# A change to a kernel

A Trainium2 kernel in raw Bass. Each change is traced through the code before it is run; then its result is given, and at the end why.

## The inputs

From the reference program:

~~~python
kernel_name = 'mk_early_fusion_d4_tok_img768_r4_2c52f2'
~~~

The reference program's inputs, by name, type and shape:

~~~text
x: float32 [16, 3, 84, 84]
txt: float32 [16, 77, 192]
L0_tok_conv_w: float32 [192, 3, 16, 16]
L0_tok_conv_b: float32 [192]
L0_tok_pos_table: float32 [1024, 192]
L0_attn_W_qkv: float32 [576, 192]
L0_attn_b_qkv: float32 [576]
L0_ffn_ln1_g: float32 [192]
L0_ffn_ln1_b: float32 [192]
L0_ffn_qkv_w: float32 [192, 576]
L0_ffn_qkv_b: float32 [576]
L0_ffn_proj_w: float32 [192, 192]
L0_ffn_proj_b: float32 [192]
L0_ffn_ln2_g: float32 [192]
L0_ffn_ln2_b: float32 [192]
L0_ffn_gate_w: float32 [192, 8]
L0_ffn_w1: float32 [8, 192, 768]
L0_ffn_b1: float32 [8, 768]
L0_ffn_w2: float32 [8, 768, 192]
L0_ffn_b2: float32 [8, 192]
L1_attn_qkv_w: float32 [576, 192]
L1_attn_qkv_b: float32 [576]
L1_attn_ln_g: float32 [192]
L1_attn_ln_b: float32 [192]
L1_ffn_ln_gamma: float32 [192]
L1_ffn_ln_beta: float32 [192]
L1_ffn_router_w: float32 [192, 8]
L1_ffn_w1: float32 [8, 192, 768]
L1_ffn_w2: float32 [8, 768, 192]
L2_attn_W_q_lin: float32 [192, 192]
L2_attn_b_q_lin: float32 [192]
L2_attn_W_k_lin: float32 [192, 192]
L2_attn_b_k_lin: float32 [192]
L2_attn_W_v_lin: float32 [192, 192]
L2_attn_b_v_lin: float32 [192]
L2_attn_W_q_loc: float32 [192, 192]
L2_attn_b_q_loc: float32 [192]
L2_attn_W_k_loc: float32 [192, 192]
L2_attn_b_k_loc: float32 [192]
L2_attn_W_v_loc: float32 [192, 192]
L2_attn_b_v_loc: float32 [192]
L2_attn_W_out: float32 [192, 192]
L2_attn_b_out: float32 [192]
L2_attn_W_g1: float32 [576, 192]
L2_attn_b_g1: float32 [192]
L2_attn_W_g2: float32 [192, 192]
L2_attn_b_g2: float32 [192]
L2_attn_gamma1: float32 [192]
L2_attn_beta1: float32 [192]
L2_ffn_P: float32 [8, 192, 16]
L2_ffn_C: float32 [8, 64, 16]
L2_ffn_W1: float32 [8, 64, 16, 32]
L2_ffn_b1: float32 [8, 64, 32]
L2_ffn_W2: float32 [8, 64, 32, 16]
L2_ffn_b2: float32 [8, 64, 16]
L2_ffn_G1: float32 [128, 64]
L2_ffn_g1b: float32 [64]
L2_ffn_G2: float32 [64, 192]
L2_ffn_g2b: float32 [192]
L3_attn_w_attn: float32 [192, 576]
L3_attn_w_proj: float32 [192, 192]
L3_attn_b_proj: float32 [192]
L3_ffn_gate_weight: float32 [16, 192]
L3_ffn_Wg: float32 [16, 768, 192]
L3_ffn_Wu: float32 [16, 768, 192]
L3_ffn_Wd: float32 [16, 192, 768]
L3_ffn_Ws_g: float32 [384, 192]
L3_ffn_Ws_u: float32 [384, 192]
L3_ffn_Ws_d: float32 [192, 384]
~~~

## The kernel

This version passes the check below. Parts that the changes do not touch are left out, as marked.

~~~python
from contextlib import ExitStack
import concourse.bass as bass
from concourse import mybir
B = 16
L = 102
NP = 25
D = 192
C = 2
K = D // C
H = 12
HD = D // H
RG = 4
HT = H // RG
HP = 32
T = B * L
CONV_K = 6
# ... lines 17 to 22 stand in the diff
FM = F // 128
NS = 8
NR = 16
# ... lines 26 to 28 left out
PAIRS = ((1, 1), (1, 2), (2, 1), (2, 2), (1, 3), (3, 1), (2, 3), (3, 2))
# ... lines 30 to 45 left out
ds = bass.ds
PACKS = {
# ... lines 48 to 58 left out
    "l3f": [("choose", K, C * 2 * 2 * E3), ("behind", 2 * E3, 1), ("ws_g", K, C * FS), ("ws_u", K, C * FS),
            ("ws_d", 128, SM * D)],
    "l3a": [("wq", K, C * HT * 128), ("wk", K, C * HT * 128), ("wv", K, C * D), ("causal", L, L),
# ... lines 62 to 69 left out
LATE = ("l3a", "l3f")
# ... lines 71 to 83 left out
class Steps:
    def __init__(self, eng, sem, before=0):
        self.eng, self.sem, self.before, self.n = eng, sem, before, 0
    def done(self, ins):
        ins.then_inc(self.sem, 1)
        self.n += 1
    def wait(self):
        self.eng.wait_ge(self.sem, self.before + self.n)
# ... lines 92 to 94 left out
    for _ in range(n):
        pe.matmul(bank, halves[:, 0:128], halves[:, :], start=True, stop=True)
class Memory:
    def __init__(self, nc, g, stack, phase):
        self.nc, self.stack, self.phase = nc, stack, phase
# ... lines 100 to 104 left out
        for sem in self.used:
# ... lines 106 to 108 left out
    def sb(self, name, shape, dt=F32):
        return self.stack.enter_context(self.nc.sbuf_tensor(f"{self.phase}_{name}", shape, dt))
    def sem(self, name):
        handle = self.nc.alloc_semaphore(f"{self.phase}_{name}", self.bank[len(self.used)])
        self.used.append(handle)
        return handle
def embed(nc, g, dram):
    with ExitStack() as stack:
# ... lines 117 to 127 left out
        block = stack.enter_context(nc.Block())
        @block.sync
        def _(sp):
            sp.dma_start(pack[:, :], dram["pack_tok"]).then_inc(loaded, 16)
            sp.dma_start(g["h"][NP:L, 0:B, :], dram["txt"].rearrange("b t d -> t b d")).then_inc(txt_loaded, 16)
            for name in PACKS:
                if name not in ("tok",) + LATE:
                    sp.dma_start(g["pack_" + name][:, :], dram["pack_" + name]).then_inc(g["packs_loaded"], 16)
            for q in range(G):
                sp.wait_ge(emb_ready, q + 1)
                for j in range(GB):
                    sp.dma_start(g["h"][0:NP, q * GB + j, :], emb[j * NP:(j + 1) * NP, q, :]).then_inc(moved, 16)
            sp.wait_ge(moved, 16 * B)
            sp.wait_ge(txt_loaded, 16)
# ... lines 142 to 150 stand in the diff
            for q in range(G):
                for k in range(CONV_K):
                    last = pe.matmul(ps[0:GB * NP, 0, q, 0:D], x[:, k, q * GB * NP:(q + 1) * GB * NP], w[:, k, :],
                                     start=(k == 0), stop=(k == CONV_K - 1))
                last.then_inc(emb_ps, 1)
        @block.vector
        def _(dve):
            dve.wait_ge(loaded, 16)
            dve.tensor_tensor(bias[:, :], f.at("pos"), f.at("conv_b"), ALU.add).then_inc(bias_ready, 1)
            dve.wait_ge(bias_ready, 1)
            for q in range(G):
                dve.wait_ge(emb_ps, q + 1)
                dve.tensor_tensor(emb[:, q, :], ps[0:GB * NP, 0, q, 0:D], bias[:, :], ALU.add).then_inc(emb_ready, 1)
class Norm:
    def __init__(self, m, g, name, per_iter=1):
        self.stats = m.sb(name + "_stats", [L, 2, 6])
        self.moments = m.sb(name + "_moments", [L, 2, 2])
        self.shifted = m.sb(name + "_shifted", [L, 2])
        self.rstd = m.sb(name + "_rstd", [L, 2])
# ... lines 170 to 176 stand in the diff
        dve.memset(self.pause[:, :], 0.0)
        for j in range(2):
# ... lines 179 to 184 stand in the diff
    def pool(self, pool, i):
        pool.wait_ge(self.var_ready, i + 1)
        pool.tensor_tensor(self.rstd[:, :], self.shifted[:, :], self.neg_half, ALU.pow).then_inc(self.rstd_ready, 1)
def retention(nc, g):
# ... lines 189 to 192 left out
    with ExitStack() as stack:
# ... lines 194 to 209 left out
        block = stack.enter_context(nc.Block())
# ... lines 211 to 277 left out
        def _(act):
            def turned(q, a):
                act.wait_ge(xT_ps, 2 * q + a + 1)
                act.activation(xT[:, q % 2, :, 2 * a:2 * a + 2, :].rearrange("p c b n -> p c (b n)"),
                               pair_bank(0, K)[:, 0:C * 2 * L].rearrange("p (c n) -> p c n", c=C), ACT.Copy)\
                   .then_inc(xT_ready, 1)
            def projected(q, side, dst, bias):
                act.wait_ge(qk_ps, 2 * q + side + 1)
                for co in range(C):
                    last = act.activation(dst[:, co, :, :].rearrange("p b n -> p (b n)"), qk_bank(side, co),
                                          ACT.Identity, bias=bias[:, co:co + 1])
                if side:
                    last.then_inc(qk_ready, 1)
            for a in range(2):
                turned(0, a)
            for q in range(G):
                projected(q, 0, qT, w.at("bq"))
                if q + 1 < G:
                    turned(q + 1, 0)
                projected(q, 1, kT, w.at("bk"))
                if q + 1 < G:
                    turned(q + 1, 1)
        @block.gpsimd
        def _(pool):
            for q in range(G):
                pool.wait_ge(var_ready, q + 1)
                pool.tensor_tensor(rstd[:, :], shifted[:, :], g["const"].at("neg_half16")[:, 0:GB], ALU.pow)\
                    .then_inc(rstd_ready, 1)
        @block.vector
        def _(dve):
            steps = Batch(dve, dve_steps)
            def normalise(q):
# ... lines 310 to 317 left out
                for b in range(GB):
                    dve.tensor_scalar(z[:, q % 2, b, :], h[:, GB * q + b, :], moments[:, q % 2, b, 0:1],
                                      rstd[:, b:b + 1], ALU.subtract, ALU.mult).then_inc(z_ready, 1)
# ... lines 321 to 328 left out
            def decayed(q):
                dve.wait_ge(s_ps, q + 1)
                dve.tensor_tensor(sT[:, :, :], pair_bank(2, L)[:, 0:NG].rearrange("p (b n) -> p b n", b=GB),
                                  w.at("decay").unsqueeze(1).broadcast_to([L, GB, L]), ALU.mult).then_inc(s_ready, 1)
            normalise(0)
            normalise(1)
            for q in range(G):
# ... lines 336 to 339 left out
                decayed(q)
                if q + 2 < G:
# ... lines 342 to 348 stand in the diff
    ps, h, x = g["ps"], g["h"], g.get("x")
    two_norms = residual != "plain"
    keep = residual == "keep"
    ahead = 2
    earlier = g["earlier_moves"][experts] if experts else 0
    back = [g["rows_z"], x] if experts else []
    freed = 2
    with ExitStack() as stack:
        m = Memory(nc, g, stack, phase)
        norm = Norm(m, g, "norm")
        norm2 = Norm(m, g, "norm2") if two_norms else None
# ... lines 360 to 363 left out
        if conv:
# ... lines 365 to 374 left out
        if mask:
            mask_bf = m.sb("mask_bf", [L, HT, L], BF16)
            ident_bf = m.sb("ident_bf", [L, L], BF16)
        if project:
            oT = m.sb("oT", [K, 2, C, L])
            y = m.sb("y", [L, 2, D])
        dve_steps, const_ready = m.sem("dve_steps"), m.sem("const_ready")
        enter_steps, k_ready = m.sem("enter_steps"), m.sem("k_ready")
# ... lines 383 to 386 left out
        s_ps, below_ready, p_ready = m.sem("s_ps"), m.sem("below_ready"), m.sem("p_ready")
        pT_ps, pT_ready, o_ps, o_ready = m.sem("pT_ps"), m.sem("pT_ready"), m.sem("o_ps"), m.sem("o_ready")
# ... lines 389 to 394 stand in the diff
            raw_loaded, parts_ready, parts_stored = m.sem("raw_loaded"), m.sem("parts_ready"), m.sem("parts_stored")
            raw = g["pack_l0f"][:, 0:NM * 32]
            parts = [g["pack_l1a"][:, n * NM * 16:(n + 1) * NM * 16].bitcast(BF16) for n in range(2)]
            parts.append(g["pack_l0a"][:, 0:NM * 16].bitcast(BF16))
        block = stack.enter_context(nc.Block())
# ... lines 400 to 412 left out
        def _(pe):
# ... lines 414 to 443 left out
            def scores(n, j):
                if not conv:
# ... lines 446 to 449 left out
                if conv:
# ... lines 451 to 453 left out
                if mask:
# ... lines 455 to 457 left out
                qs, ks = (q2, k2) if conv else (qT, kT)
                for t in range(HT):
                    for r in range(RG):
                        rows = slice(HP * r, HP * (r + 1))
                        last = pe.matmul(ps[0:L, j, r, t * L:(t + 1) * L], qs[rows, j, t, :], ks[rows, j, t, :],
                                         start=not mask, stop=True, skip_group_check=bool(mask))
# ... lines 464 to 483 left out
            fill(pe, g, ps[:, 0, 0, :], 24 if experts else 12)
# ... lines 485 to 489 left out
            pe.wait_ge(const_ready, 3 if mask else 1)
            scores(0, 0)
            turn(0, 0)
            with pe.Fori(0, B // 2) as i:
                for j in range(2):
# ... lines 495 to 500 left out
                    if project:
                        out_transposes(i, j)
                    values(i + 1, j)
                    if project:
# ... lines 505 to 507 left out
        def _(act):
            def xT_copies(n, j):
                act.wait_ge(xT_ps, 2 * n + j + 1)
                if two_norms:
                    for c in range(C):
                        last = act.activation(xT[:, j, c, :], zT_at(j)[:, c * L:(c + 1) * L], ACT.Identity,
                                              scale=w.at("g")[:, c:c + 1], bias=w.at("b")[:, c:c + 1])
                        if keep:
                            last = act.activation(g["xT_all"][:, c, ds(2 * n + j, 1), :],
# ... lines 517 to 521 left out
            def qk_copies(n, j):
                act.wait_ge(qkv_ps, 2 * n + j + 1)
                for bank, dst, bias in ((0, qT, "bq"), (1, kT, "bk")) if conv else ((0, qT, "bq"),):
                    if bias in w.where:
                        for t in range(HT):
                            last = act.activation(dst[:, j, t, :], ps[:, j, bank, t * L:(t + 1) * L],
                                                  ACT.Identity, bias=w.at(bias)[:, t:t + 1])
                    else:
                        last = act.activation(dst[:, j, :, :].rearrange("p t n -> p (t n)"),
# ... lines 531 to 547 left out
            if conv:
                act.wait_ge(const_ready, 1)
# ... lines 550 to 553 left out
            with act.Fori(0, B // 2) as i:
                for j in range(2):
                    head_oT_copies(i, j)
                    xT_copies(i + 1, j)
                    exponentials(i + j, 1 - j)
                    if project:
# ... lines 560 to 565 stand in the diff
                def relay(n):
                    sp.wait_ge(g["gathered"][n % 4], 16 * 8 * earlier + 16 * 4 * (n // 4 + 1))
                    sp.sem_inc(rows_back, 1)
                if keep:
                    sp.dma_start(raw, dram["sub_up"]).then_inc(raw_loaded, 16)
                for n in range(3):
                    relay(n)
                if keep:
                    for n in range(3):
                        sp.wait_ge(parts_ready, 2 * n + 1)
# ... lines 576 to 582 stand in the diff
        def _(pool):
            def take_rows_back(n):
                for b in range(2 * n, 2 * n + 2):
                    for k in range(2):
                        pool.indirect_dma_start(back[k][:, b, :], None, g["ys"],
# ... lines 588 to 590 left out
            if experts:
                take_rows_back(0)
            pool.memset(v[:, :, :, 0:HD + 1], 1.0)
            pool.memset(v[:, :, :, HD + 1:HP], 0.0).then_inc(const_ready, 1)
            for n in range(ahead):
                if experts:
                    take_rows_back(n + 1)
                norm.pool(pool, n)
                if two_norms:
                    norm2.pool(pool, n)
# ... lines 601 to 609 left out
            if experts:
                for i in range(B // 2):
                    if i + 3 < B // 2:
                        take_rows_back(i + 3)
                    norm.pool(pool, i + ahead)
                    norm2.pool(pool, i + ahead)
            else:
                with pool.Fori(0, B // 2) as i:
                    norm.pool(pool, i + ahead)
                    if two_norms:
                        norm2.pool(pool, i + ahead)
        @block.vector
        def _(dve):
            if mask:
                for t in range(HT):
                    last = dve.tensor_copy(mask_bf[:, t, :], w.at(mask))
                last.then_inc(const_ready, 1)
# ... lines 627 to 653 stand in the diff
                dve.wait_ge(qkv_ps, 2 * n + j + 1)
                if not conv:
# ... lines 656 to 668 left out
                if conv:
                    dve.wait_ge(qk_ready, 2 * n + j + 1)
                    for a, src, dst, own_w, side_w in ((0, qT, q2, 0, 1), (1, kT, k2, 2, 3)):
                        mix = w.at("mix")
                        dve.tensor_scalar(side[:, j, a, :, :], src[:, j, :, :], mix[:, side_w:side_w + 1], None,
                                          ALU.mult)
                        steps.done(dve.tensor_scalar(dst[:, j, :, :], src[:, j, :, :], mix[:, own_w:own_w + 1],
                                                     None, ALU.mult))
                    steps.wait()
                    for a, dst in ((0, q2), (1, k2)):
                        left = dve.tensor_tensor(dst[:, j, :, 1:L], dst[:, j, :, 1:L], side[:, j, a, :, 0:L - 1],
                                                 ALU.add)
                    left.then_inc(left_added, 1)
                    dve.wait_ge(left_added, 2 * n + j + 1)
                    for a, dst in ((0, q2), (1, k2)):
# ... lines 684 to 696 stand in the diff
                dve.tensor_reduce(peaks, banked(j), AX.X, ALU.max).then_inc(top_ready, 1)
                dve.wait_ge(top_ready, 2 * n + j + 1)
                dve.tensor_tensor(p[:, j, :, :, :], banked(j), peaks.unsqueeze(3).broadcast_to([L, RG, HT, L]),
                                  ALU.subtract).then_inc(below_ready, 1)
            def divide(i, j, steps):
# ... lines 702 to 706 left out
                into = g["o_all"][:, ds(2 * i + j, 1), :].squeeze(1) if keep else o[:, j, :]
                dve.tensor_tensor(into.rearrange("p (r t n) -> p t r n", r=RG, t=HT), heads[:, :, :, 0:HD],
                                  sums.unsqueeze(3).broadcast_to([L, HT, RG, HD]), ALU.mult).then_inc(o_ready, 1)
            def add_up(i, j, steps):
                tile = ds(2 * i + j, 1)
                if project:
# ... lines 713 to 719 left out
                if residual == "normed":
                    dve.tensor_tensor(x[:, tile, :], x[:, tile, :], add, ALU.add)
# ... lines 722 to 731 stand in the diff
                entering = Steps(dve, enter_steps, enter_own * i + entered)
# ... lines 733 to 743 stand in the diff
def gated_fusion(nc, g):
    w = g["l2a"]
    ident = g["const"].at("ident")
    ps, h, x, xT, o = g["ps"], g["h"], g["x"], g["xT_all"], g["o_all"]
    with ExitStack() as stack:
# ... lines 749 to 772 left out
        block = stack.enter_context(nc.Block())
# ... lines 774 to 784 left out
        def _(pe):
# ... lines 786 to 815 left out
            def mix_transposes(q):
# ... lines 817 to 819 left out
                for n in range(2):
                    for c in range(C):
                        for b in range(GB):
                            src = lin_o[:, q % 2, b, :] if n == 0 else o[:, q * GB + b, :]
                            last = pe.transpose(ps[0:K, 0, n * C + c, b * L:(b + 1) * L], src[:, c * K:(c + 1) * K],
# ... lines 825 to 923 left out
        def _(pool):
            pool.memset(lin_v[:, :, D:D + 1], 1.0).then_inc(ones_ready, 1)
        @block.vector
        def _(dve):
# ... lines 928 to 945 left out
            def lin_results(q):
# ... lines 947 to 956 left out
                for n in range(2):
                    last = dve.tensor_tensor(lin_o[:, q % 2, 2 * n:2 * n + 2, :], pair_at(1, 0, n),
                                             lin_d[:, 2 * n:2 * n + 2].unsqueeze(2).broadcast_to([L, 2, D]), ALU.mult)
# ... lines 960 to 968 left out
            def fuse(q):
                dve.wait_ge(gate_open, q + 1)
                steps.wait()
                steps.done(dve.tensor_tensor(diff[:, :, :], diff[:, :, :], gate[:, :, :], ALU.mult))
# ... lines 973 to 981 left out
            def add_up(q):
                dve.wait_ge(y_ps, q + 1)
                steps.wait()
                for n in range(2):
                    pair = slice(q * GB + 2 * n, q * GB + 2 * n + 2)
                    last = dve.tensor_tensor(h[:, pair, :], h[:, pair, :], pair_at(0, 2, n), ALU.add)
                last.then_inc(y_added, 1)
            dve.wait_ge(ones_ready, 1)
            for q in range(G + 1):
# ... lines 991 to 1002 left out
                if q:
                    fuse(q - 1)
# ... lines 1005 to 1011 stand in the diff
class Batch:
    def __init__(self, eng, sem):
        self.eng, self.sem, self.n = eng, sem, 0
    def done(self, ins):
        ins.then_inc(self.sem, 1)
        self.n += 1
    def wait(self):
        self.eng.wait_ge(self.sem, self.n)
def routed_experts(nc, g, dram, phase, pack, func, two_norms):
    w, const = g[pack], g["const"]
    ident, iota = const.at("ident"), const.at("iota")
    bias = "b2" in g["down_fields"][phase]
    ps, h, x = g["ps"], g["h"], g["x"]
    xs, ys = g["xs"], g["ys"]
    width = g["down_width"][phase]
    NE = B * E01
    with ExitStack() as stack:
        m = Memory(nc, g, stack, phase)
# ... lines 1030 to 1035 left out
        z = g["rows_z"]
# ... lines 1037 to 1044 left out
        share = g["share"]
        picked = m.sb("picked", [L, B, 2, E01])
        both = m.sb("both", [L, B, E01])
        before = [m.sb(f"before{n}", [L, 8 + B, E01]) for n in range(2)]
# ... lines 1049 to 1079 left out
        x_loaded, earlier = g["x_loaded"], g["earlier_moves"][phase]
# ... lines 1081 to 1089 left out
        block = stack.enter_context(nc.Block())
        def down_at(expert, name):
            start, cols = g["down_fields"][phase][name]
            return down[:, ds(expert, 1), start:start + cols].squeeze(1)
# ... lines 1094 to 1104 left out
        def _(sp):
            def load_up(i):
                if i >= 3:
                    sp.wait_ge(hid_ps, 2 * (i - 2))
                sp.dma_start(up[:, i % 3, :, :],
                             dram[phase + "_up"][ds(expert_of(sp, i), 1)].rearrange("e p (c n) -> p (e c) n", c=C))\
                  .then_inc(up_loaded[i % 3], 16)
            def store(i):
                sp.wait_ge(y_ready, i + 1)
                sp.dma_start(ys[i * 128:(i + 1) * 128, :], y[:, i % 2, :]).then_inc(stored[i % 2], 16)
            for e in range(E01):
                sp.dma_start(down[:, e, :], dram[phase + "_down"][e]).then_inc(down_loaded, 16)
            sp.wait_ge(z_ready, B)
            sp.dma_start(xs.rearrange("(b t) d -> t b d", b=B), z[:, 0:B, :]).then_inc(z_stored, 16)
            sp.wait_ge(owner_ready, 1)
            for i in range(3):
                load_up(i)
            for i in range(TILES):
                if i + 3 < TILES:
                    load_up(i + 3)
                if i:
                    store(i - 1)
            store(TILES - 1)
            for j in range(2):
                sp.wait_ge(stored[j], 16 * ((TILES + 1 - j) // 2))
        @block.gpsimd
        def _(pool):
            for n in range(1 + two_norms):
                pool.wait_ge(var_ready, n + 1)
                pool.tensor_tensor(rstd[:, :], shifted[:, :], neg_half, ALU.pow).then_inc(rstd_ready, 1)
            pool.wait_ge(z_stored, 16)
            pool.wait_ge(tokens_ready, 1)
            for i in range(TILES):
                if i >= 3:
                    pool.wait_ge(xtT_ps, i - 2)
                pool.indirect_dma_start(xt[:, i % 3, :], None, xs,
                                        bass.IndirectOffsetOnAxis(ap=tokens[:, i:i + 1], axis=0))\
                    .then_inc(x_loaded[i % 3], 16)
# ... lines 1143 to 1249 left out
        def _(dve):
            steps = Batch(dve, dve_steps)
            def normalise_all(n, src, dst, each):
                for b in range(B):
                    steps.done(dve.bn_stats(stats[:, b, :], src[:, b, :]))
# ... lines 1255 to 1260 left out
                for b in range(B):
                    each(dve.tensor_scalar(dst[:, b, :], src[:, b, :], moments[:, b, 0:1], rstd[:, b:b + 1],
                                           ALU.subtract, ALU.mult))
# ... lines 1264 to 1266 left out
            residual = x
            if two_norms:
                normalise_all(0, h, z0, steps.done)
                steps.wait()
                residual = z0
            normalise_all(int(two_norms), residual, z, lambda ins: ins.then_inc(z_ready, 1))
            steps.done(dve.tensor_tensor(h[:, 0:B, :], h[:, 0:B, :], residual[:, 0:B, :], ALU.add))
# ... lines 1274 to 1296 left out
            steps.done(dve.reciprocal(share[:, 0, 0:B], total[:, :]))
            steps.wait()
            steps.done(dve.tensor_tensor(share[:, 1, 0:B], share[:, 0, 0:B], ratio[:, :], ALU.mult))
# ... lines 1300 to 1306 left out
            steps.done(dve.tensor_scalar(held[:, :], before[0][:, 8 + B - 1, :], 1.0 / 128, None, ALU.mult))
# ... lines 1308 to 1319 left out
            steps.done(dve.scalar_tensor_tensor(rank[:, :, :],
                                                tiles_of[1][:, 3:3 + E01].unsqueeze(1).broadcast_to([L, B, E01]), 128.0,
                                                rank[:, :, :], ALU.mult, ALU.add))
# ... lines 1323 to 1332 left out
            for k in range(2):
                last = dve.tensor_tensor(where[:, :, k, :], picked[:, :, k, :], rank[:, :, :], ALU.mult)
# ... lines 1335 to 1349 left out
            dve.tensor_tensor(named[:, :, 0, :], at_tile[:, :, :],
                              const.at("sample").unsqueeze(2).broadcast_to([L, 2 * B, TILES]), ALU.mult)
            dve.tensor_scalar(named[:, :, 1, :], at_tile[:, :, :], const.at("token"), None, ALU.mult)\
# ... lines 1353 to 1360 left out
            dve.scalar_tensor_tensor(tokens[:, :], token_sums[:, 0:TILES], float(L), token_sums[:, TILES:2 * TILES],
                                     ALU.mult, ALU.add).then_inc(tokens_ready, 1)
            def rows_turned(i):
# ... lines 1364 to 1366 left out
                for c in range(C):
                    last = dve.tensor_scalar(xtT[:, i % 2, c, :], turned(i)[:, c * 128:(c + 1) * 128],
                                             w.at("g")[:, c:c + 1], w.at("b")[:, c:c + 1], ALU.mult, ALU.add)
# ... lines 1370 to 1391 left out
def sub_gates(nc, g, dram, sub, base):
# ... lines 1393 to 1398 left out
    with ExitStack() as stack:
# ... lines 1400 to 1413 left out
        share = m.sb("share", [L, GB * NS])
# ... lines 1415 to 1433 left out
        weights_loaded, spread_loaded, spread_ready = m.sem("weights_loaded"), m.sem("spread_loaded"), m.sem("spread_ready")
        spread_raw = wide[0:96, :, :, :, :].rearrange("p h b r k -> p (h b r k)")
        block = stack.enter_context(nc.Block())
# ... lines 1437 to 1449 left out
        def _(sp):
            if base == 0:
                sp.dma_start(spread_raw, dram["sub_spread"]).then_inc(spread_loaded, 16)
                for n, (p, q) in enumerate(PAIRS):
# ... lines 1454 to 1461 stand in the diff
                sp.wait_ge(z2_ready, (c + 1) * GB)
                there = slice(base + c * GB, base + (c + 1) * GB)
# ... lines 1464 to 1466 left out
                for n, (p, q) in enumerate(PAIRS):
# ... lines 1468 to 1473 left out
                        sp.dma_start(gs[32 * a:32 * (a + 1), n, :, cols, :],
                                     g_parts[32 * n:32 * (n + 1), c, a, :, :, :]).then_inc(gs_moved, 16)
# ... lines 1476 to 1482 stand in the diff
            pool.tensor_tensor(rstd[:, :], shifted[:, :], g["const"].at("neg_half16")[:, 0:HALF], ALU.pow)\
                .then_inc(rstd_ready, 1)
        @block.tensor
        def _(pe):
# ... lines 1487 to 1493 left out
            def project(n):
# ... lines 1495 to 1532 left out
            project(0)
            scores(0)
            project(1)
            for n in range(HALF):
# ... lines 1537 to 1540 left out
                if n + 2 < HALF:
                    project(n + 2)
# ... lines 1543 to 1631 left out
        def _(dve):
# ... lines 1633 to 1643 left out
            def normed(n):
                if n >= GB:
                    dve.wait_ge(xT_ps, n - GB + 1)
                dve.tensor_scalar(z[:, n % GB, :], h[:, base + n, :], moments[:, n, 0:1], rstd[:, n:n + 1],
                                  ALU.subtract, ALU.mult).then_inc(z_ready, 1)
# ... lines 1649 to 1671 left out
            def shares(c):
                dve.wait_ge(few_exp, c + 1)
                steps.done(dve.tensor_reduce(share[:, :], few[:, :, :], AX.X, ALU.add))
                steps.wait()
                steps.done(dve.reciprocal(share[:, :], share[:, :]))
# ... lines 1677 to 1679 left out
                elif base == 0:
                    dve.wait_ge(spread_ready, 1)
                for half in range(2):
                    mine = share[:, :].rearrange("p (b r h) -> p b r h", b=GB, h=2)[:, :, :, half:half + 1]
# ... lines 1684 to 1689 left out
            for n in range(HALF):
# ... lines 1691 to 1700 left out
                dve.tensor_scalar(minus[:, n % 2, :], best[:, :, 0], -1.0, None, ALU.mult).then_inc(minus_ready, 1)
# ... lines 1702 to 1719 left out
                dve.scalar_tensor_tensor(gate[:, n % 2, :, :], marked[:, :, 0:NM], MARK, expo[:, :, :],
                                         ALU.is_ge, ALU.mult).then_inc(gate_ready, 1)
# ... lines 1722 to 1728 left out
def sub_experts(nc, g, sub, base):
# ... lines 1730 to 1738 left out
    with ExitStack() as stack:
# ... lines 1740 to 1745 left out
        block = stack.enter_context(nc.Block())
# ... lines 1747 to 1754 left out
        def _(pe):
            def up_products(n, q):
                s, t, r = order[n]
                pe.wait_ge(hid_ready, tiles * q + ago(ups, n) + 1 + ups)
                pe.matmul(up_bank(n), up_parts[:, s, t * 128:(t + 1) * 128], zs[:, s, ds(q * GB, GB), :],
                          start=True, stop=True).then_inc(up_ps, 1)
            def gates_spread(n, q):
                s, t, r = order[n]
                pe.wait_ge(gated_ready, tiles * q + ago(gates, n) + 1 + kept)
                pe.matmul(gate_bank(n), spread[:, t % 8, :], gs[:, 2 * (s % 2) + t // 8, r, ds(q * GB, GB), :],
# ... lines 1765 to 1785 left out
        def _(act):
            act.sem_inc(hid_ready, ups)
            with act.Fori(0, chunks) as q:
                for n, (s, t, r) in enumerate(order):
                    act.wait_ge(up_ps, tiles * q + n + 1)
                    act.wait_ge(gated_ready, tiles * q + ago(kept, n) + 1 + kept)
                    act.activation(hidden[:, n % kept, :], up_bank(n), ACT.Gelu_apprx_tanh,
                                   bias=w.at("b1")[:, s * MT + t:s * MT + t + 1]).then_inc(hid_ready, 1)
        @block.vector
        def _(dve):
            dve.sem_inc(gated_ready, kept)
            dve.sem_inc(comb_ready, 1)
            with dve.Fori(0, chunks) as q:
                def add_sums(half):
                    dve.wait_ge(comb_ps, 2 * q + half + 1)
                    part = comb[:, half, ds(q * GB + base, GB), :]
                    dve.tensor_tensor(part, part, sums.rearrange("p (a n) -> p a n", a=GB), ALU.add)\
                       .then_inc(comb_added, 1)
                    dve.wait_ge(comb_added, 2 * q + half + 1)
                    dve.tensor_tensor(part, part, per_sum[:, half, ds(q * GB, GB), :], ALU.mult).then_inc(comb_ready, 1)
                for n in range(tiles):
                    if n == per_half + RG:
                        add_sums(0)
                    dve.wait_ge(gate_ps, tiles * q + n + 1)
                    dve.wait_ge(hid_ready, ups + tiles * q + n + 1)
                    dve.tensor_tensor(gated[:, n % (2 * RG), :], hidden[:, n % kept, :], gate_bank(n), ALU.mult)\
                       .then_inc(gated_ready, 1)
                add_sums(1)
def sub_output(nc, g, sub):
    w = g["l2f"]
    ps, h, comb = g["ps"], g["h"], sub["comb"]
    with ExitStack() as stack:
# ... lines 1818 to 1821 left out
        block = stack.enter_context(nc.Block())
        @block.tensor
        def _(pe):
            with pe.Fori(0, B // 2) as i:
                for j in range(2):
                    pe.wait_ge(h_ready, 2 * i + j + 1)
                    for half in range(2):
                        last = pe.matmul(ps[0:64, j, 1, 0:L], w.at("g1", 2)[:, half, :], comb[:, half, ds(2 * i + j, 1), :],
                                         start=(half == 0), stop=(half == 1))
                    last.then_inc(h_ps, 1)
                for j in range(2):
                    pe.wait_ge(h_ready, 2 + 2 * i + j + 1)
                    pe.wait_ge(y_ready, 2 * i + j + 1)
                    pe.matmul(ps[0:L, j, 2, 0:D], hT[:, j, :], w.at("g2"), start=True, stop=True).then_inc(y_ps, 1)
        @block.scalar
        def _(act):
            act.sem_inc(h_ready, 2)
            with act.Fori(0, B // 2) as i:
                for j in range(2):
                    act.wait_ge(h_ps, 2 * i + j + 1)
                    act.activation(hT[:, j, :], ps[0:64, j, 1, 0:L], ACT.Gelu_apprx_tanh, bias=w.at("g1b"))\
                       .then_inc(h_ready, 1)
        @block.vector
        def _(dve):
            dve.sem_inc(y_ready, 2)
            with dve.Fori(0, B // 2) as i:
                for j in range(2):
                    dve.wait_ge(y_ps, 2 * i + j + 1)
                    dve.tensor_tensor(y[:, j, :], ps[0:L, j, 2, 0:D], w.at("g2b"), ALU.add).then_inc(y_ready, 1)
                for j in range(2):
                    tile = ds(2 * i + j, 1)
                    dve.wait_ge(y_ready, 2 + 2 * i + j + 1)
                    dve.tensor_tensor(h[:, tile, :], h[:, tile, :], y[:, j:j + 1, :], ALU.add).then_inc(added, 1)
                dve.wait_ge(added, 2 * i + 2)
def sub_feed_forward(nc, g, dram):
    with ExitStack() as stack:
        def sb(name, shape, dt=F32):
            return stack.enter_context(nc.sbuf_tensor("sub_" + name, shape, dt))[:]
        sub = {"comb": sb("comb", [128, 2, B, L]), "up": sb("up", [128, NS, NM * 32], BF16),
               "down": sb("down", [128, NS, MT, HP]), "spread": sb("spread", [96, 8, 128], BF16)}
        with ExitStack() as inner:
            sub["zs"] = inner.enter_context(nc.sbuf_tensor("sub_zs", [128, NS, HALF, L], BF16))[:]
            sub["gs"] = inner.enter_context(nc.sbuf_tensor("sub_gs", [96, 4, RG, HALF, L], BF16))[:]
            sub["per_sum"] = inner.enter_context(nc.sbuf_tensor("sub_per_sum", [128, 2, HALF, L], F32))[:]
            for base in (0, HALF):
                sub_gates(nc, g, dram, sub, base)
                sub_experts(nc, g, sub, base)
        sub_output(nc, g, sub)
def chosen_feed_forward(nc, g, dram, out):
# ... lines 1871 to 1876 left out
    with ExitStack() as stack:
# ... lines 1878 to 1921 left out
        block = stack.enter_context(nc.Block())
# ... lines 1923 to 1931 left out
        def _(sp):
            def load_up(e):
                if e >= RING:
                    sp.wait_ge(up_ps, FM * (e - RING + 1))
                for dst, name in ((wg, "l3_gate"), (wu, "l3_up")):
                    sp.dma_start(dst[:, e % RING, :, :], dram[name][e].rearrange("p (c n) -> p c n", c=C))\
                      .then_inc(up_loaded[e % RING], 16)
            def load_down(e):
                if e >= RING:
                    sp.wait_ge(part_ps, e - RING + 1)
                sp.dma_start(wd[:, e % RING, :, :], dram["l3_down"][e].rearrange("p (c n) -> p c n", c=FM))\
                  .then_inc(down_loaded[e % RING], 16)
            for e in range(RING):
                load_up(e)
                load_down(e)
            sp.wait_ge(z_ready, B)
            sp.dma_start(xln.rearrange("(b t) d -> t b d", b=B), x[:, :, :]).then_inc(x_stored, 16)
            sp.wait_ge(h_ready, G)
            sp.dma_start(out.rearrange("b t d -> t b d"), h[:, 0:B, :]).then_inc(out_stored, 16)
            for e in range(RING, E3):
                load_up(e)
                load_down(e)
            sp.wait_ge(x_stored, 16)
            sp.wait_ge(out_stored, 16)
        @block.tensor
        def _(pe):
# ... lines 1958 to 1999 left out
            for half in range(2):
                for n, src in enumerate(lists):
                    last = pe.transpose(ps[0:L, 0, n, half * 2 * E3:(half + 1) * 2 * E3],
                                        src[:, half * L:(half + 1) * L], ident[0:2 * E3, 0:2 * E3])
# ... lines 2004 to 2084 left out
        def _(pool):
            pool.wait_ge(var_ready, 1)
            pool.tensor_tensor(rstd[:, :], shifted[:, :], g["const"].at("neg_half16"), ALU.pow).then_inc(rstd_ready, 1)
            for q in range(G):
                for t in range(SM):
# ... lines 2090 to 2092 left out
                    pool.tensor_tensor(hidden[:, q % 2, t, :], act_gate[:, q % 2, t, :], act_up[:, q % 2, t, :],
                                       ALU.mult).then_inc(hidden_ready, 1)
# ... lines 2095 to 2120 left out
        def _(dve):
# ... lines 2122 to 2130 left out
            for b in range(B):
                dve.tensor_scalar(x[:, b, :], h[:, b, :], moments[:, b, 0:1], rstd[:, b:b + 1],
                                  ALU.subtract, ALU.mult).then_inc(z_ready, 1)
# ... lines 2134 to 2154 left out
            front, behind, back, back_behind = [
                ps[0:L, 0, n, 0:4 * E3].rearrange("p (a e) -> p a e", a=2)[:, :, E3 * (n // 2):E3 * (n // 2 + 1)]
                for n in (0, 1, 2, 3)]
            steps.done(dve.tensor_copy(later[:, :, :], back))
# ... lines 2159 to 2163 left out
            steps.done(dve.tensor_tensor(apart[:, :, :], apart[:, :, :], first[:, :, :], ALU.mult))
# ... lines 2165 to 2167 left out
            def weighted(e):
# ... lines 2169 to 2171 left out
                for a in range(2):
                    last = dve.tensor_scalar(part[:, e % 2, a, :], part_bank(e)[:, a * D:(a + 1) * D],
                                             chosen_score[:, a, e:e + 1], None, ALU.mult)
                last.then_inc(part_ready, 1)
            for e in range(E3):
                for t in range(FM):
# ... lines 2178 to 2181 left out
                    dve.tensor_tensor(expert_hidden[:, e % 2, t, :, :].rearrange("p a n -> p (a n)"),
                                      expert_gate[:, n % 4, :], up_bank(n)[:, 2 * L:4 * L], ALU.mult).then_inc(up_used, 1)
                if e:
                    weighted(e - 1)
# ... lines 2186 to 2192 stand in the diff
             "gathered": [stack.enter_context(nc.semaphore(f"gathered{q}")) for q in range(G)],
             "earlier_moves": {"l0": 0, "l1": 1}}
# ... lines 2195 to 2197 left out
        for scope, names in ((stack, ("const", "l2f")), (to_layer_2, ("l2a",)),
                             (to_layer_1, ("l0a", "l0f", "l0r", "l1a", "l1r"))):
            for name in names:
                if name == "l2a":
                    continue
                g["pack_" + name] = scope.enter_context(
                    nc.sbuf_tensor("pack_" + name, [128, offsets(name)[1]], F32))
# ... lines 2205 to 2213 stand in the diff
        g["up_parts"] = nc.dram_tensor("up_parts", [3, NS * NR, NM * 32], BF16).ap()
        g["z_parts"] = nc.dram_tensor("z_parts", [3, NS * NR, B, L], BF16).ap()
# ... lines 2216 to 2223 stand in the diff
        embed(nc, g, dram)
        layers = [lambda: retention(nc, g),
                  lambda: (softmax_attention(nc, g, "l0f", "normed"),
                           routed_experts(nc, g, dram, "l0", "l0r", ACT.Gelu, False)),
# ... lines 2228 to 2236 stand in the diff
def lay_rows(w):
    n = w.shape[1]
    return w.reshape(C, K, n).transpose(1, 0, 2).reshape(K, C * n)
def kernel(**inputs):
# ... lines 2241 to 2265 left out
    steps = np.arange(L)
    ahead = steps[None, :] - steps[:, None]
    decay = np.where(ahead >= 0, f32(0.99) ** ahead.astype(f32), 0.0) / f32(np.sqrt(f32(D)))
# ... lines 2269 to 2301 left out
    apart = np.abs(ahead)
# ... lines 2303 to 2332 left out
    fields["l3f"] = {"choose": lay_rows(np.concatenate([gate3, none, none, gate3], 1)),
# ... lines 2334 to 2337 left out
    fields["l3a"] = {"wq": lay_rows(heads(w3[:, :D])), "wk": lay_rows(heads(w3[:, D:2 * D])),
                     "wv": lay_rows(w3[:, 2 * D:]), "causal": np.where(ahead <= 0, 0.0, NEG).astype(f32),
# ... lines 2340 to 2347 left out
    for pack in PACKS:
# ... lines 2349 to 2352 left out
        arrays["pack_" + pack] = arr
    nc = bacc.Bacc("TRN2", target_bir_lowering=False, num_devices=1)
    feed, dram = {}, {}
    for name, arr in arrays.items():
        feed["in_" + name] = np.ascontiguousarray(arr)
        dram[name] = nc.dram_tensor("in_" + name, arr.shape, mybir.dt.from_np(arr.dtype), kind="ExternalInput").ap()
    out = nc.dram_tensor("out", (B, L, D), F32, kind="ExternalOutput").ap()
    build(nc, dram, out)
    r = run_bass_kernel_spmd(nc, [feed], core_ids=[0])
    return r.results[0]["out"]
~~~

## The check

Each version is built for the chip and then run in the instruction-level simulator with its race detector on. The run must end, and the outputs must be finite and agree with the reference within bounds. A version can fail by a data race, a semaphore race, a deadlock, NaN or inf, wrong values, a read of memory that it has not written, or a refusal by the build. The simulator fills memory that was never written with NaN and refuses most reads of bytes that still belong to an earlier tile.

## Change 1, to the kernel above

~~~diff
--- before.py
+++ after.py
@@ -17,6 +17,7 @@
 GB = 4
 G = B // GB
 NG = GB * L
+PADS = 6
 EPS = 1e-5
 E01 = 8
 F = 768
@@ -142,9 +143,10 @@
             sp.wait_ge(g["packs_loaded"], 16 * (len(PACKS) - 1 - len(LATE)))
         @block.gpsimd
         def _(pool):
-            pool.memset(g["h"][:, B:B + 4, :], 0.0)
-            pool.memset(g["rows_z"][:, B:B + 4, :], 0.0)
-            pool.memset(g["share"][:, :, B:B + 4], 0.0)
+            pool.memset(g["h"][:, B:B + PADS, :], 0.0)
+            pool.memset(g["rows_z"][:, B:B + PADS, :], 0.0)
+            pool.memset(g["x"][:, B:B + PADS, :], 0.0)
+            pool.memset(g["share"][:, :, B:B + PADS], 0.0)
         @block.tensor
         def _(pe):
             pe.wait_ge(loaded, 16)
@@ -170,7 +172,7 @@
         self.pause = m.sb(name + "_pause", [1, 1])
         self.neg_half = g["const"].at("neg_half")
         self.var_ready, self.rstd_ready = m.sem(name + "_var_ready"), m.sem(name + "_rstd_ready")
-    def vector(self, dve, i, steps, src, dst):
+    def begin(self, dve, steps, src):
         for j in range(2):
             steps.done(dve.bn_stats(self.stats[:, j, :], src[j]))
         steps.wait()
@@ -179,6 +181,7 @@
             steps.done(dve.bn_aggr(self.moments[:, j, :], self.stats[:, j, :]))
         steps.wait()
         dve.tensor_scalar(self.shifted[:, :], self.moments[:, :, 1], EPS, None, ALU.add).then_inc(self.var_ready, 1)
+    def apply(self, dve, i, src, dst):
         dve.wait_ge(self.rstd_ready, i + 1)
         return [dve.tensor_scalar(dst[j], src[j], self.moments[:, j, 0:1], self.rstd[:, j:j + 1],
                                   ALU.subtract, ALU.mult) for j in range(2)]
@@ -342,7 +345,8 @@
                     normalise(q + 2)
             for a in range(2):
                 add_up(G - 1, a)
-def softmax_attention(nc, g, phase, residual, mask=None, conv=False, project=True, dram=None, experts=None):
+def softmax_attention(nc, g, phase, residual, mask=None, conv=False, project=True, dram=None, experts=None,
+                      loads=None):
     w = g[phase]
     wq, wk, wv = w.at("wq", C), w.at("wk", C), w.at("wv", C)
     ident = g["const"].at("ident")
@@ -389,6 +393,8 @@
         oT_ps, oT_ready, y_ps = m.sem("oT_ps"), m.sem("oT_ready"), m.sem("y_ps")
         if experts:
             rows_back = m.sem("rows_back")
+        if loads:
+            pack_loaded = m.sem("pack_loaded")
         y_taken = m.sem("y_taken")
         side_free, o_before = (y_taken, 0) if project else (o_ready, freed)
         if keep:
@@ -560,6 +566,11 @@
                         oT_copies(i, j)
                     qk_copies(i + 1, j)
                     pT_copies(i + j, 1 - j)
+        if loads:
+            @block.sync
+            def _(sp):
+                sp.dma_start(g["pack_" + loads][:, :], dram["pack_" + loads]).then_inc(pack_loaded, 16)
+                sp.wait_ge(pack_loaded, 16)
         if experts:
             @block.sync
             def _(sp):
@@ -576,7 +587,7 @@
                         sp.dma_start(g["up_parts"][n], parts[n]).then_inc(parts_stored, 16)
                 for n in range(3, B // 2):
                     relay(n)
-                sp.sem_inc(rows_back, ahead)
+                sp.sem_inc(rows_back, PADS // 2)
                 if keep:
                     sp.wait_ge(parts_stored, 48)
         @block.gpsimd
@@ -627,27 +638,32 @@
                 dve.tensor_copy(ident_bf[:, :], ident[0:L, 0:L]).then_inc(const_ready, 1)
             dve.sem_inc(side_free, freed)
             enter_own = 4 + 6 * two_norms + 4 * conv + 4 * bool(experts)
-            def first_norm(n, steps):
-                tile = [ds(2 * n + j, 1) for j in range(2)]
+            def pair(n):
+                return [ds(2 * n + j, 1) for j in range(2)]
+            def add_rows_back(n, steps):
+                dve.wait_ge(rows_back, n + 1)
+                for k in range(2):
+                    if k:
+                        steps.wait()
+                    for tile in pair(n):
+                        steps.done(dve.scalar_tensor_tensor(h[:, tile, :], back[k][:, tile, :], g["share"][:, k, tile],
+                                                            h[:, tile, :], ALU.mult, ALU.add))
+            def begin_first(n, steps):
                 if experts:
-                    dve.wait_ge(rows_back, n + 1)
-                    for k in range(2):
-                        for j in range(2):
-                            steps.done(dve.scalar_tensor_tensor(
-                                h[:, tile[j], :], back[k][:, tile[j], :],
-                                g["share"][:, k, tile[j]], h[:, tile[j], :], ALU.mult, ALU.add))
-                        steps.wait()
+                    steps.wait()
                     dve.memset(norm.pause[:, :], 0.0)
-                for ins in norm.vector(dve, n, steps, [h[:, tile[j], :] for j in range(2)],
-                                       [x[:, tile[j], :] for j in range(2)]):
+                norm.begin(dve, steps, [h[:, tile, :] for tile in pair(n)])
+            def end_first(n, steps):
+                for ins in norm.apply(dve, n, [h[:, tile, :] for tile in pair(n)], [x[:, tile, :] for tile in pair(n)]):
                     steps.done(ins)
-            def last_norm(n, steps):
-                tile = [ds(2 * n + j, 1) for j in range(2)]
+            def begin_last(n, steps):
                 if two_norms:
                     steps.wait()
                     dve.memset(norm2.pause[:, :], 0.0)
-                for ins in (norm2 if two_norms else norm).vector(
-                        dve, n, steps, [(x if two_norms else h)[:, tile[j], :] for j in range(2)],
+                (norm2 if two_norms else norm).begin(dve, steps, [(x if two_norms else h)[:, tile, :] for tile in pair(n)])
+            def end_last(n):
+                for ins in (norm2 if two_norms else norm).apply(
+                        dve, n, [(x if two_norms else h)[:, tile, :] for tile in pair(n)],
                         [z[:, j:j + 1, :] for j in range(2)]):
                     ins.then_inc(z_ready, 1)
             def values_and_keys(n, j, steps):
@@ -684,13 +700,6 @@
                         last = dve.tensor_tensor(dst[:, j, :, 0:L - 1], dst[:, j, :, 0:L - 1],
                                                  side[:, j, a, :, 1:L], ALU.add)
                     last.then_inc(mixed_ready, 1)
-            entering = Steps(dve, enter_steps)
-            if two_norms:
-                first_norm(0, entering)
-            last_norm(0, entering)
-            dve.wait_ge(const_ready, 3 if mask else 1)
-            for j in range(2):
-                values_and_keys(0, j, entering)
             def below_maximum(n, j):
                 dve.wait_ge(s_ps, 2 * n + j + 1)
                 peaks = top[:, j, :].rearrange("p (r t) -> p r t", r=RG)
@@ -722,10 +731,27 @@
                 else:
                     dve.tensor_tensor(h[:, tile, :], h[:, tile, :], add, ALU.add)
             own = 2
+            entering = Steps(dve, enter_steps)
+            if experts:
+                add_rows_back(0, entering)
             if two_norms:
-                first_norm(1, entering)
-            last_norm(1, entering)
+                begin_first(0, entering)
+                end_first(0, entering)
+            begin_last(0, entering)
+            end_last(0)
+            if experts:
+                add_rows_back(1, entering)
+            if two_norms:
+                begin_first(1, entering)
+                end_first(1, entering)
+            dve.wait_ge(const_ready, 3 if mask else 1)
+            for j in range(2):
+                values_and_keys(0, j, entering)
             below_maximum(0, 0)
+            begin_last(1, entering)
+            end_last(1)
+            if experts:
+                add_rows_back(2, entering)
             entered = entering.n
             with dve.Fori(0, B // 2) as i:
                 steps = Steps(dve, dve_steps, own * i)
@@ -733,11 +759,17 @@
                 for j in range(2):
                     below_maximum(i + j, 1 - j)
                     divide(i, j, steps)
-                    if two_norms and j == 0:
-                        first_norm(i + 2, entering)
+                    if j:
+                        begin_last(i + 2, entering)
+                    elif two_norms:
+                        begin_first(i + 2, entering)
                     values_and_keys(i + 1, j, entering)
-                    if j == 1:
-                        last_norm(i + 2, entering)
+                    if j:
+                        end_last(i + 2)
+                    elif two_norms:
+                        end_first(i + 2, entering)
+                    if j and experts:
+                        add_rows_back(i + 3, entering)
                     if not keep:
                         add_up(i, j, steps)
                 assert steps.n == own and entering.n == enter_own, (steps.n, entering.n)
@@ -1005,7 +1037,7 @@
                     add_up(q - 1)
 def local_and_linear(nc, g, dram):
     with ExitStack() as stack:
-        g["xT_all"] = stack.enter_context(nc.sbuf_tensor("xT_all", [K, C, B + 4, L], F32))
+        g["xT_all"] = stack.enter_context(nc.sbuf_tensor("xT_all", [K, C, B + 2, L], F32))
         g["o_all"] = stack.enter_context(nc.sbuf_tensor("o_all", [L, B, D], F32))
         softmax_attention(nc, g, "l2a", "keep", mask="band", project=False, dram=dram, experts="l1")
         gated_fusion(nc, g)
@@ -1454,8 +1486,7 @@
                     sp.dma_start(sub["up"][n * NR:(n + 1) * NR, :, :],
                                  up_dram[p - 1].rearrange("(s k) n -> k s n", s=NS)).then_inc(weights_loaded, 16)
                 sp.dma_start(sub["down"].rearrange("p s t r -> p (s t r)"), dram["sub_down"]).then_inc(weights_loaded, 16)
-                for name in LATE:
-                    sp.dma_start(g["pack_" + name][:, :], dram["pack_" + name]).then_inc(weights_loaded, 16)
+                sp.dma_start(g["pack_l3a"][:, :], dram["pack_l3a"]).then_inc(weights_loaded, 16)
             for c in range(chunks):
                 cols = slice(c * GB, (c + 1) * GB)
                 sp.wait_ge(z3_ready, (c + 1) * GB)
@@ -1476,7 +1507,7 @@
             sp.wait_ge(zs_loaded, 16 * chunks * len(PAIRS))
             sp.wait_ge(gs_moved, 16 * chunks * 3 * RG)
             if base == 0:
-                sp.wait_ge(weights_loaded, 16 * (len(PAIRS) + 1 + len(LATE)))
+                sp.wait_ge(weights_loaded, 16 * (len(PAIRS) + 2))
         @block.gpsimd
         def _(pool):
             pool.wait_ge(var_ready, 1)
@@ -2186,7 +2217,7 @@
             weighted(E3 - 1)
 def build(nc, dram, out):
     with ExitStack() as stack, ExitStack() as to_layer_2, ExitStack() as to_layer_1:
-        g = {"h": stack.enter_context(nc.sbuf_tensor("h", [L, B + 4, D], F32)),
+        g = {"h": stack.enter_context(nc.sbuf_tensor("h", [L, B + PADS, D], F32)),
              "ps": stack.enter_context(nc.psum_tensor("ps", [128, 2, 4, 512], F32)),
              "packs_loaded": stack.enter_context(nc.semaphore("packs_loaded")),
              "x_loaded": [stack.enter_context(nc.semaphore(f"x_loaded{j}")) for j in range(3)],
@@ -2205,9 +2236,9 @@
                 g[name] = Fields(g["pack_" + name], name)
         l2a = to_layer_1.enter_context(nc.sbuf_tensor("pack_l2a", [128, offsets("l2a")[1]], F32))
         g["pack_l2a"], g["l2a"] = l2a, Fields(l2a, "l2a")
-        g["x"] = to_layer_1.enter_context(nc.sbuf_tensor("x", [L, B + 4, D], F32))
-        g["rows_z"] = to_layer_1.enter_context(nc.sbuf_tensor("rows_z", [L, B + 4, D], F32))
-        g["share"] = to_layer_1.enter_context(nc.sbuf_tensor("share", [L, 2, B + 4], F32))
+        g["x"] = to_layer_1.enter_context(nc.sbuf_tensor("x", [L, B + PADS, D], F32))
+        g["rows_z"] = to_layer_1.enter_context(nc.sbuf_tensor("rows_z", [L, B + PADS, D], F32))
+        g["share"] = to_layer_1.enter_context(nc.sbuf_tensor("share", [L, 2, B + PADS], F32))
         g["slot"] = to_layer_1.enter_context(nc.sbuf_tensor("slot", [L, 2 * B], U32))
         g["xs"] = nc.dram_tensor("rows_in", [T, D], F32).ap()
         g["ys"] = nc.dram_tensor("slots_out", [TILES * 128, D], F32).ap()
@@ -2216,8 +2247,8 @@
         g["down_fields"] = {"l0": {"w": (0, FM * D), "b1": (FM * D, FM), "b2": (FM * D + FM, D)},
                             "l1": {"w": (0, FM * D)}}
         g["down_width"] = {"l0": FM * D + FM + D, "l1": FM * D}
-        def late_packs():
-            for name in LATE:
+        def late_packs(*names):
+            for name in names:
                 g["pack_" + name] = stack.enter_context(
                     nc.sbuf_tensor("pack_" + name, [128, offsets(name)[1]], F32))
                 g[name] = Fields(g["pack_" + name], name)
@@ -2228,9 +2259,9 @@
                   lambda: softmax_attention(nc, g, "l1a", "both", conv=True, project=False, experts="l0"),
                   lambda: routed_experts(nc, g, dram, "l1", "l1r", ACT.Silu, True),
                   lambda: local_and_linear(nc, g, dram),
-                  lambda: (to_layer_1.close(), late_packs(), sub_feed_forward(nc, g, dram)),
-                  lambda: (to_layer_1.close(), to_layer_2.close(),
-                           softmax_attention(nc, g, "l3a", "plain", mask="causal")),
+                  lambda: (to_layer_1.close(), late_packs("l3a"), sub_feed_forward(nc, g, dram)),
+                  lambda: (to_layer_1.close(), to_layer_2.close(), late_packs("l3f"),
+                           softmax_attention(nc, g, "l3a", "plain", mask="causal", dram=dram, loads="l3f")),
                   lambda: (to_layer_1.close(), to_layer_2.close(), chosen_feed_forward(nc, g, dram, out))]
         for layer in layers:
             layer()
~~~

### Trace

1. Hunks in order.
   - `PADS = 6` is added.
   - Embed's Pool memsets cover tiles 16..21 of `h`, `rows_z` and `share`, and newly of `x`.
   - `Norm.vector` is split into `begin` (stats, moments, shifted, `var_ready`) and `apply` (`rstd_ready` wait, two `tensor_scalar`).
   - `softmax_attention` gains `loads`, a semaphore `pack_loaded` and an SP block that DMAs one pack.
   - `sem_inc(rows_back, ahead)` becomes `PADS // 2`, from 2 to 3.
   - The DVE norm functions split into `add_rows_back`, `begin_first`, `end_first`, `begin_last` and `end_last`. Prologue and loop are reordered, and the row addition runs one pair further ahead.
   - `xT_all` drops from 20 to 18 tiles.
   - `sub_gates` loads only `pack_l3a`, with a final wait of `len(PAIRS) + 2`.
   - `h`, `x`, `rows_z` and `share` grow to B + 6. `late_packs(*names)` allocates `l3a` before the sub layer and `l3f` before layer 3 attention.

2. Bounds. In the loop i = 0..7.
   - `add_rows_back(i + 3)` at i = 0 touches tiles 6,7. At i = 4 it touches 14,15, and at i = 7, with n = 10, tiles 20,21. The size is 22, so the last index fits in `h`, `x`, `rows_z` and `share`.
   - `begin_first(i + 2)` and `begin_last(i + 2)` reach n = 9, tiles 18,19.
   - `xT_copies(i + 1, j)` writes `xT_all` at `ds(2 * n + j, 1)`, with maximum 2*8 + 1 = 17. Eighteen tiles hold it.

3. Are pad tiles defined before their read? `back[1]` is `x`. Tiles 20,21 of `x` are never written by a norm, since `end_first` stops at 19. Without an initial value, this would be a read of memory that it has not written, and a zero share does not excuse it. The line `pool.memset(g["x"][:, B:B + PADS, :], 0.0)` writes them, and `g["x"]` is created in `build` above `embed(nc, g, dram)`. `h`, `rows_z` and `share` have their own memsets to tile 21. The printed routed code writes `z[:, 0:B]`, `h[:, 0:B]` and `share[..., 0:B]` only. Normed pads stay (0 - 0) * rstd = 0, so they remain finite.

4. `rows_back` count. SP relays n = 0,1,2, then 3..7, eight increments, then adds 3: total 11. DVE waits `n + 1`: 1, 2, 3 in the prologue, 4 at i = 0, 8 at i = 4 and 11 at i = 7. This is exactly met. The old value of 2 would have stopped at 10, and the hunk changes it.

5. Can DVE's earlier wait close a cycle with Pool? Pool issues take 0, take 1, norm(0), norm2(0), take 2, norm(1), norm2(1), then per trip take i+3, norm(i+2), norm2(i+2). DVE needs rows 0, first(0), last(0), rows 1 (take 1 precedes norm(0)), first(1), values 0, last(1), then rows 2 (take 2 precedes norm(1)). In trip i it needs first(i+2), last(i+2), rows i+3, and take i+3 precedes norm(i+2). The orders agree.
   With `keep`, SP stands at `parts_ready` between relay 2 and relay 3. DVE now needs relay 3 in trip 0. The producer of `parts_ready` is in left-out lines. If it follows Pool's norm2(1), DVE has reached `begin_last(1)` before the loop, so nothing circular is visible.

6. `gathered[n % 4]` is shared by n and n + 4. Could take 4 raise it before relay 0 waited? Take 4 is in Pool trip 1, behind `norm.pool(2)`. That waits on DVE's `begin_first(2)`, behind `add_rows_back(2)`, which needed `rows_back` at 3, reached after relays 0..2. The same chain holds for take 5 and relay 1. The ordering is stronger than before.

7. Prologue order. `below_maximum(0, 0)` now precedes `end_last(1)`. Does `scores(0, 0)` need z of pair 1? PE issues `scores(0, 0)` and `turn(0, 0)` before its loop. Scalar copies xT for pair `i + 1` inside its loop, so pair 1 is turned there. Part of the PE prologue is left out, but the printed Scalar order gives pair 1 no place before the first scores. `const_ready` is raised by Pool before its first norm and by DVE earlier in its own stream, so delaying that wait is harmless.

8. Same-engine read after write, which the Trainium skill's VectorE page says the drain does not make safe.
   - `add_rows_back`: k = 0 writes two `h` tiles with `steps.done`. k = 1 begins with `steps.wait()` before rereading `h`.
   - The trailing wait was removed, but `begin_first` opens with `steps.wait()` under `if experts:`, before `bn_stats` reads `h`. For pair i+3 that comes a trip later, with `entered` and `enter_own * i` carrying the count.
   - `begin_last` with two norms waits before reading the `x` written by `end_first`. For plain it reads `h` of pair i+2, while `add_up` writes pair i.

9. Now `begin_last(i + 2)` runs before `values_and_keys(i + 1, 1)`, so the `qkv_ps` wait for z(i+1, 1) no longer stands before it. Can `bn_aggr` overwrite `moments` while `end_last(i + 1)` still reads? Inside `begin`, the `steps.wait()` after `bn_stats` waits for increments of instructions queued behind those reads, and VectorE is strict FIFO. Pool rewrites `rstd` only after `var_ready`, raised later still. z itself is rewritten in `end_last(i + 2)`, still after the values wait for j = 1.
   `shifted` is rewritten only after the preceding apply waited `rstd_ready`, so Pool has read it.

10. Step counts per trip: `begin_last` 4, first norm 6, conv 4, rows 4. This equals `enter_own = 4 + 6 * two_norms + 4 * conv + 4 * bool(experts)`. The assertion is met. `own` is untouched.

11. Late packs. `weights_loaded` gets 8 + 1 + 1 = 10 DMAs and the wait is 16*10. `pack_l3f` is allocated before attention is called, its DMA is waited on by SP inside that block, and its reader `chosen_feed_forward` comes in a later block. `dram=dram` is passed. One more semaphore comes from the bank, whose size is left out. The plain phase has no `norm2`, `rows_back` or parts semaphores, so it has room relative to the `keep` phase.

12. Space. `h`, `x` and `rows_z` each grow 2*192*4 = 1536 B and `share` 16 B: 4624 B in layers 0 and 1. With `xT_all` shrunk by 2*2*102*4 = 1632 B, layer 2a nets +2992 B. The sub layer gains 1536 B in `h` and loses all of `pack_l3f`. The totals cannot be formed from the printed lines.

13. Weighing. No fault was found. The riskiest new access is `add_rows_back(10)` on tiles 20,21 of `x`. It is closed by the new `x` memset, the B + PADS sizes and the three extra `rows_back` increments. The remaining doubt is SBUF space in the routed layers and the left-out lines. The forecast is that the version passes.

Verdict before the run: it passes the check (chance of passing: 82 in 100).

### Result

The version passed the check. It also gave the right result on a Trainium2 chip.

## Why change 1 passed

A near version read memory that it had not written, or went out of bounds:

~~~text
RuntimeError: Attempt to read data for sbuf tensor x (id: 15) accessed memory that's uninitialized
~~~

From that version to this one:

~~~diff
--- before.py
+++ after.py
@@ -146,4 +146,5 @@
             pool.memset(g["h"][:, B:B + PADS, :], 0.0)
             pool.memset(g["rows_z"][:, B:B + PADS, :], 0.0)
+            pool.memset(g["x"][:, B:B + PADS, :], 0.0)
             pool.memset(g["share"][:, :, B:B + PADS], 0.0)
         @block.tensor
~~~

The line that decides this is `pool.memset(g["x"][:, B:B + PADS, :], 0.0)`. The loop now calls `add_rows_back(i + 3, entering)`. At i = 7 that is pair 10, tiles 20 and 21. `back = [g["rows_z"], x]`, so the k = 1 step reads those tiles of `x`.

No norm writes them: `end_first(i + 2, entering)` stops at pair 9, tiles 18 and 19. A zero `share` does not excuse the read of unwritten bytes.

The near version lacks only that memset. Its message names `sbuf tensor x` and `uninitialized`, which fits this read; the instruction is not named, so tiles 20 and 21 are the likely place.

The passing kernel before the change needed no such memset. It read `x` only up to tile 19, and the first `softmax_attention`, called with "normed" and no experts, had already written tiles 16 to 19 through `first_norm(i + 2, entering)`.

The sizes `B + PADS` = 22 hold the index, and `sp.sem_inc(rows_back, PADS // 2)` brings the count to 8 + 3 = 11, which pair 10 waits for. The rule comes from the code and the message.

The trace in hindsight. The forecast was right. Step 3 decided it: tiles 20 and 21 of `x` get no norm write and depend on the new memset. Steps 2 and 4 recount correctly, with 22 tiles and 11 increments.

Step 6 is false in "The ordering is stronger than before". Take 4 stands behind `begin_first(2)`, which follows a `rows_back` wait of 3; the old `first_norm(2)` also waited for 3 before raising `var_ready`. The ordering is equal.

Steps 5, 7, 11 and 12 rested partly on left-out lines: the `parts_ready` producer, the PE prologue, the semaphore bank and the SBUF total. The pass settles these for the checker, and the right result on the chip shows no harm there.

To carry over. When a software-pipelined loop reads one pair further ahead, recount the last trip for each source buffer, and find who writes the new pad tiles, since a buffer that an earlier phase used to fill may not be filled that far.
